# A change to a kernel

A Trainium2 kernel in raw Bass. Each change is traced through the code before it is run; then its result is given, and at the end why.

## The inputs

The reference program's inputs, by name, type and shape:

~~~text
L0_attn_a_u: float32 [16, 256, 128]
L0_attn_a_A_log: float32 [64]
L0_attn_a_D: float32 [128]
L0_attn_a_C_re: float32 [128, 64]
L0_attn_a_C_im: float32 [128, 64]
L0_attn_a_log_dt: float32 [128]
L0_attn_b_W_attn: float32 [768, 128]
L0_attn_b_W_proj: float32 [128, 512]
L0_ffn_Wg: float32 [128, 8]
L0_ffn_bg: float32 [8]
L0_ffn_W1: float32 [8, 128, 256]
L0_ffn_b1: float32 [8, 256]
L0_ffn_W2: float32 [8, 256, 128]
L0_ffn_b2: float32 [8, 128]
~~~

## The kernel

This version passes the check below. Parts that the changes do not touch are left out, as marked.

~~~python
import math
from contextlib import ExitStack
from dataclasses import dataclass
import numpy as np
import concourse.bass as bass
from concourse import mybir
F32 = mybir.dt.float32
F16 = mybir.dt.float16
U32 = mybir.dt.uint32
I32 = mybir.dt.int32
ALU = mybir.AluOpType
ACT = mybir.ActivationFunctionType
AX_X = mybir.AxisListType.X
P = 128
BATCH, SEQ, D = 16, 256, 128
HALVES = SEQ // P
TILES = BATCH * HALVES
STATES = 64
EXPERTS, HIDDEN = 8, 256
HBLK = HIDDEN // P
HEADS, SETS = 16, 4
HD = D // HEADS
# ... lines 23 to 28 stand in the diff
FFN_TILES = 4
FFN_CHUNKS = TILES // FFN_TILES
CH = FFN_TILES * P
QUADS, LANES = 4, 4
SLOT = 32
SCALE = 1.0 / math.sqrt(HD)
PAIRS = SETS // 2
TILE = 3 * BANK
BOTH = None
STEPS_Q = (((0, 0, 0), (1, 0, 0), (2, 1, BOTH)),
# ... lines 39 to 42 left out
STEPS_B = 4 * QUADS
PROBS = 7
KEYS, SWAPPED = SETS, SETS + 1
RDEN_MIN, RDEN_MAX = 1e-15, 1e25
MASKED = -1e38
WSCALE = 64.0
W_MIN, W_MAX, B1_MAX = 2.0 ** -3, 2.0 ** 7, 2.0 ** 13
B2_SCALE = 4.0
COMB = FFN_TILES * EXPERTS
COMB_ROWS = 3 * COMB
# ... lines 53 to 59 stand in the diff
    f = np.arange(SEQ)
    ang = 2.0 * np.pi * np.outer(f, n) / FREQ
    cos, sin = np.cos(ang), -np.sin(ang)
    nyq = np.cos(np.pi * n)
    sin_packed = sin.copy()
    sin_packed[0] = nyq
    forward = np.concatenate([cos, sin_packed])
    cos_last = cos[:P].copy()
    cos_last[0] = nyq
    taps = np.concatenate([cos, sin, cos_last])
    weight = np.full((SEQ, 1), 2.0 / FREQ)
    weight[0] = 1.0 / FREQ
    inverse = np.concatenate([weight * cos, np.concatenate([nyq[None] / FREQ, (weight * sin)[1:]])])
    def by_sample(m):
        return np.ascontiguousarray(m.T.reshape(HALVES, P, m.shape[0]).transpose(1, 0, 2)).astype(np.float32)
    inv = np.ascontiguousarray(inverse.reshape(4, P, SEQ).transpose(1, 0, 2)).astype(np.float32)
    return by_sample(forward), by_sample(taps), inv
def shape_constants():
    forward, taps, inverse = dft_constants()
    k = np.arange(P)[:, None]
    return {
# ... lines 81 to 87 stand in the diff
        "c_expert": np.tile(np.arange(EXPERTS, dtype=np.float32), (P, FFN_TILES, 1)),
    }
def build(nc, dr, out):
    with ExitStack() as ctx:
        build_in(nc, dr, out, ctx)
def build_in(nc, dr, out, ctx):
    def sb(name, shape, dt=F32, of=ctx):
        return of.enter_context(nc.sbuf_tensor(name, shape, dt))
    def sem(name):
        return ctx.enter_context(nc.semaphore(name))
    psum = ctx.enter_context(nc.psum_tensor("psum", [P, 8 * BANK], F32))
    def bank(n):
        return psum[:, n * BANK:(n + 1) * BANK]
    stream = sb("stream", [P, TILES, D])
    mixed = sb("mixed", [P, TILES, D])
    good = sb("good", [P, 2])
    bad = sb("bad", [1, 1], I32)
    bad_weights, bad_scores = sb("bad_weights", [1, 1]), sb("bad_scores", [1, 1])
    widest = sb("widest", [P, 2 * EXPERTS])
    extent = sb("extent", [P, 4])
    extents = sb("extents", [1, 4])
    within = sb("within", [1, 4])
    normed = sb("normed", [P, TILES, D])
    stats = sb("stats", [P, TILES, 6])
    meanvar = sb("meanvar", [P, TILES, 2])
    rstd = sb("rstd", [P, TILES])
# ... lines 114 to 120 stand in the diff
    bg = sb("bg", [P, EXPERTS])
    w1 = sb("w1_parts", [P, 2, EXPERTS, HIDDEN], F16)
    b1 = sb("b1", [P, EXPERTS * HBLK + EXPERTS])
    w2 = sb("w2_parts", [P, 2, EXPERTS * HBLK, D], F16)
    b2, b2_parts = sb("b2", [EXPERTS, D]), sb("b2_parts", [COMB_ROWS, CH], F16)
    eye_half = sb("eye_half", [P, P], F16)
    wqkv = sb("wqkv", [P, (SETS + 2) * D])
    wqkv_parts = sb("wqkv_parts", [P, 2, SETS + 2, D], F16)
    wproj = sb("wproj", [P, SETS, D])
    xt, xt_parts = sb("xt", [P, 2, CH]), sb("xt_parts", [P, 2, 2, CH], F16)
    logits, top = sb("logits", [P, 2, FFN_TILES, EXPERTS]), sb("top", [P, 2, FFN_TILES, 8])
    top_at, top_no = sb("top_at", [P, 2, FFN_TILES, 8], U32), sb("top_no", [P, 2, FFN_TILES, 2])
    gap, wpair = sb("gap", [P, 2, FFN_TILES]), sb("wpair", [P, 2, 2, FFN_TILES])
    pick = sb("pick", [P, 2, 2, FFN_TILES, EXPERTS])
    comb, comb_y = sb("comb", [P, 2, FFN_TILES, EXPERTS]), sb("comb_y", [P, 2, FFN_TILES, EXPERTS])
# ... lines 136 to 153 stand in the diff
        yhat = sb("yhat", [P, 2, 4, BANK], of=own)
    with ExitStack() as own:
        at_x = sb("at_x", [P, 2, 2, SEQ], F16, of=own)
        parts = sb("parts", [P, 2, 2, SETS + 2, SEQ], F16, of=own)
        qstack = sb("qstack", [P, 2, QUADS, SETS, SEQ], F16, of=own)
        kstack = sb("kstack", [P, 2, QUADS, SEQ], F16, of=own)
        vstack = sb("vstack", [P, 2, HALVES, 2 * HD + HEADS * SLOT], of=own)
        with ExitStack() as inner:
            sb("prob_first_steps", [P, 2, TILE], of=inner)
            hidden_first = sb("hidden_first", [P, HRING, HBLK, CH], of=inner)
# ... lines 164 to 172 left out
    with ExitStack() as own:
        hidden_whole = sb("hidden_whole", [P, HRING, HBLK, CH], of=own)
        gen_w1 = sb("gen_w1", [P, EXPERTS, HIDDEN], of=own)
        gen_w2 = sb("gen_w2", [P, EXPERTS * HBLK, D], of=own)
    with ExitStack() as own:
        gen_xt = sb("gen_xt", [P, SEQ], of=own)
        gen_qk = sb("gen_qk", [P, SETS + 1, SEQ], of=own)
        gen_v = sb("gen_v", [P, HALVES, D], of=own)
# ... lines 181 to 188 left out
        o_h = sb("gen_out", [P, SETS * HALVES, HD], of=own)
        gen_tok, gen_rows = sb("gen_out_tokens", [P, SETS * D], of=own), sb("gen_out_rows", [P, SETS * P], of=own)
    BH = BATCH * HEADS
    kept_x = nc.dram_tensor("kept_x", [P, TILES, D], F32, kind="Internal").ap()
    scratch = nc.dram_tensor("qk_parts", [2, ROWS, QUADS, SETS + 2, SEQ], F16, kind="Internal").ap()
    dq = nc.dram_tensor("gen_q", [BH, SETS, HD, SEQ], F32, kind="Internal").ap()
    dk = nc.dram_tensor("gen_k", [BH, HD, SEQ], F32, kind="Internal").ap()
    dv = nc.dram_tensor("gen_v_rows", [BH, SEQ, HD], F32, kind="Internal").ap()
    do = nc.dram_tensor("gen_o", [BH, SETS, SEQ, HD], F32, kind="Internal").ap()
    x_tiles = dr["L0_attn_a_u"].rearrange("b (h p) m -> p (b h) m", p=P)
# ... lines 199 to 210 stand in the diff
        agg: object
        eps: object
        rstd: object
        out: object
    def new_norm(tag):
# ... lines 216 to 224 stand in the diff
        "transformed", "multiplied", "combined", "inverted", "conv_out"))
    xt_up, xt_copied, xt_high, xt_low, logit_up, routed, gap_exp = (sem(n) for n in (
        "xt_up", "xt_copied", "xt_high", "xt_low", "logits_up", "routed", "gap_exp"))
    combt_up, combt_copied, base_up, based = (sem(n) for n in ("comb_t_up", "comb_t_copied", "base_up", "based"))
    hid_up, relued, low_first, low_second, down_up, accum = (sem(n) for n in (
        "hidden_up", "relued", "low_first_half", "low_second_half", "down_up", "accumulated"))
    STEPS = 14
    STACK = 2 * 2 * LANES * 16
    ranged, range_up, counted, count_up, judged = (sem(n) for n in (
        "weight_ranged", "weight_range_up", "counted", "count_up", "judged"))
    zeroed, at_up, at_high, at_low, qkv_up, hi_done, lo_done, v_up, v_copied = (sem(n) for n in (
        "v_zeroed", "at_x_up", "at_x_high", "at_x_low", "qkv_up", "qk_high", "qk_low", "v_up", "v_copied"))
    s_parts = [sem(f"parts_stored{i}") for i in range(2)]
    s_stack = [sem(f"stack_landed{i}") for i in range(2)]
    scored, exped, masked, weighed = (sem(n) for n in (
        "scored", "exped", "masked", "weighed"))
    turned, inverted_den, o_normed, rows_up, in_count, projected, attn_done = (sem(n) for n in (
        "out_turned", "den_inverted", "out_normed", "rows_turned", "range_counted", "projected", "attn_done"))
    g_stream, g_weights = sem("gen_stream_landed"), sem("gen_weights_landed")
    g_pe, g_act, g_dve, g_dma = (sem(n) for n in ("gen_tensor", "gen_scalar", "gen_vector", "gen_dma"))
    l_in, l_p, l_v, l_t, l_a, l_out = (sem(n) for n in (
# ... lines 246 to 269 left out
    def gpsimd_norm_rstd(e, norm, i, t0, n):
        e.wait_ge(norm.agg, i + 1)
        e.tensor_scalar(vareps[:, t0:t0 + n], meanvar[:, t0:t0 + n, 1], EPS, None, ALU.add).then_inc(norm.eps, 1)
# ... lines 273 to 275 left out
    def vector_norm_tiles(e, norm, i, x, t0, n):
        e.wait_ge(norm.rstd, i + 1)
        for t in range(t0, t0 + n):
            last = e.tensor_scalar(normed[:, t, :], x[:, t, :], meanvar[:, t, 0:1], rstd[:, t:t + 1],
                                   ALU.subtract, ALU.mult)
        return last
    def vector_norm_out(e, norm, i, x, t0, n):
        vector_norm_tiles(e, norm, i, x, t0, n).then_inc(norm.out, 1)
    def vector_conv_stats(e, ch):
        e.wait_ge(s_x[ch], 16)
        vector_norm_stats(e, conv_norm, ch, stream, ch * CONV_TILES, CONV_TILES)
    def vector_conv_normed(e, ch):
        vector_norm_out(e, conv_norm, ch, stream, ch * CONV_TILES, CONV_TILES)
    def gpsimd_conv_rstd(e, ch):
        gpsimd_norm_rstd(e, conv_norm, ch, ch * CONV_TILES, CONV_TILES)
    def sync_loads(e):
# ... lines 292 to 312 stand in the diff
         .then_inc(s_expw, 16)
        e.dma_start(expert_no[:], dr["c_expert"]).then_inc(s_expw, 16)
        e.dma_start(b1[:], dr["b1_cols"]).then_inc(s_expw, 16)
        e.dma_start(b2[:], dr["L0_ffn_b2"]).then_inc(s_expw, 16)
        e.dma_start(b2_whole[:], dr["b2_blocks"]).then_inc(s_expw, 16)
        e.dma_start(wqkv[:], dr["w_attn_cols"]).then_inc(s_attw, 16)
        e.dma_start(wproj[:], dr["w_proj_rows"]).then_inc(s_attw, 16)
    def sync_keep(e):
        for ch in range(CONV_CHUNKS):
# ... lines 322 to 398 stand in the diff
            for flat, cut in ((w1_flat, w1), (w2_flat, w2), (qkv_flat, wqkv_parts))]
    def scalar_cut_weights(e):
        for i, (whole, landed) in enumerate(((w1_flat, s_w1), (w2_flat, s_w2))):
            e.wait_ge(landed, 16)
            e.mul(whole, whole, WSCALE).then_inc(scaled, 1)
            e.wait_ge(scaled, i + 1)
            e.copy(CUTS[i][1][0], whole).then_inc(high_cut, 1)
        e.wait_ge(s_attw, ATTW)
        e.mul(qkv_flat, wqkv[:], WSCALE).then_inc(scaled, 1)
        e.wait_ge(scaled, 3)
        e.copy(CUTS[2][1][0], qkv_flat).then_inc(high_cut, 1)
        e.wait_ge(s_expw, EXPW)
        e.mul(b2_parts[:], b2_whole[:], B2_SCALE).then_inc(b2_high, 1)
    def vector_cut_biases(e):
        low = slice(COMB, 2 * COMB)
        e.tensor_copy(eye_half[:], eye[:])
        e.wait_ge(b2_high, 1)
        e.scalar_tensor_tensor(out=b2_parts[low, :], in0=b2_whole[low, :], scalar=B2_SCALE, in1=b2_parts[low, :],
                               op0=ALU.mult, op1=ALU.subtract).then_inc(b2_cut, 1)
    def gpsimd_low_weights(e, n):
        for i, (flat, (high, low)) in enumerate(CUTS):
            share = flat.shape[1] // CONV_CHUNKS
            cols = slice(n * share, (n + 1) * share)
# ... lines 422 to 425 left out
    def tensor_forward(e, ch, pos):
        un = normed[:, ch * CONV_TILES:(ch + 1) * CONV_TILES, :].rearrange("p (b h) m -> p h b m", h=HALVES)
        i = FORWARD_ORDER[pos]
        if pos == 0:
            e.wait_ge(s_forward, 16)
            e.wait_ge(conv_norm.out, ch + 1)
        if ch:
            e.wait_ge(multiplied, 8 * (ch - 1) + 4 * (pos // 2) + 3 + pos % 2)
        for h in range(HALVES):
            last = e.matmul(bank(pos), forward[:, h, i * P:(i + 1) * P], un[:, h], start=(h == 0),
                            stop=(h == HALVES - 1))
        last.then_inc(transformed, 1)
    def vector_products(e, ch):
        for f in range(2):
            re, im = bank(2 * f), bank(2 * f + 1)
# ... lines 441 to 444 left out
            for n, (src, k) in enumerate(((re, f), (im, 2 + f), (re, 2 + f), (im, last_cos))):
                e.tensor_tensor(prod[:, f, n, :].rearrange("p (b m) -> p b m", m=D),
                                src.rearrange("p (b m) -> p b m", m=D),
                                khat[:, k:k + 1, :].to_broadcast([P, CONV_BATCHES, D]), ALU.mult)\
                 .then_inc(multiplied, 1)
    def gpsimd_combine(e, ch):
        s = ch % 2
        if ch >= 2:
            e.wait_ge(inverted, HALVES * (ch - 1))
        for f in range(2):
            e.wait_ge(multiplied, 8 * ch + 4 * f + 2)
            e.tensor_tensor(yhat[:, s, f, :], prod[:, f, 0, :], prod[:, f, 1, :], ALU.subtract).then_inc(combined, 1)
# ... lines 457 to 462 stand in the diff
                e.wait_ge(conv_out, HALVES * (ch - 1) + h + 1)
            for i in range(4):
                last = e.matmul(bank(4 + h), inverse[:, i, h * P:(h + 1) * P], yhat[:, ch % 2, i, :], start=(i == 0),
                                stop=(i == 3))
            last.then_inc(inverted, 1)
    def vector_residual(e, ch):
        for h in range(HALVES):
            e.wait_ge(inverted, HALVES * ch + h + 1)
            half = stream[:, ch * CONV_TILES:(ch + 1) * CONV_TILES, :].rearrange("p (b h) m -> p h b m", h=HALVES)[:, h]
            e.tensor_tensor(half, bank(4 + h).rearrange("p (b m) -> p b m", m=D), half, ALU.add).then_inc(conv_out, 1)
    def bias_bank(m, ch):
        return bank(6) if m is second and ch == 0 else bank(7)
# ... lines 475 to 491 left out
    def tensor_xt(e, m, ch):
# ... lines 493 to 496 left out
        for i in range(FFN_TILES):
            last = e.transpose(bank(6)[:, i * P:(i + 1) * P], normed[:, ch * FFN_TILES + i, :], eye[:])
        last.then_inc(xt_up, 1)
    def scalar_xt(e, m, ch):
# ... lines 501 to 504 left out
        e.copy(xt[:, s, :], bank(6)).then_inc(xt_copied, 1)
        if not m.whole:
            e.copy(xt_parts[:, s, 0, :], bank(6)).then_inc(xt_high, 1)
# ... lines 508 to 522 left out
    def vector_top(e, m, ch):
        n, s = m.at + ch, ch % 2
        e.wait_ge(logit_up, n + 1)
        e.tensor_tensor(logits[:, s], bias_bank(m, ch)[:, 0:FFN_TILES * EXPERTS].rearrange("p (t e) -> p t e", e=EXPERTS),
                        bg[:].rearrange("p (a e) -> p a e", a=1).to_broadcast([P, FFN_TILES, EXPERTS]), ALU.add)\
# ... lines 528 to 537 left out
    def scalar_gap(e, m, ch):
        n, s = m.at + ch, ch % 2
        e.wait_ge(routed, STEPS * n + 4)
        e.activation(gap[:, s, :], gap[:, s, :], ACT.Exp).then_inc(gap_exp, 1)
    def vector_pick(e, m, ch):
# ... lines 543 to 547 left out
        e.tensor_scalar(wpair[:, s, 1, :], gap[:, s, :], 1.0, None, ALU.add).then_inc(routed, 1)
# ... lines 549 to 551 left out
        e.tensor_tensor(wpair[:, s, 1, :], wpair[:, s, 0, :], gap[:, s, :], ALU.mult).then_inc(routed, 1)
        for k in range(2):
            last = e.tensor_tensor(pick[:, s, k], expert_no[:],
                                   top_no[:, s, :, k:k + 1].to_broadcast([P, FFN_TILES, EXPERTS]), ALU.is_equal)
        last.then_inc(routed, 1)
    def vector_comb(e, m, ch):
# ... lines 558 to 560 left out
        for k in range(2):
            last = e.tensor_tensor(pick[:, s, k], pick[:, s, k],
                                   wpair[:, s, k, :].rearrange("p (t a) -> p t a", a=1).to_broadcast(
                                       [P, FFN_TILES, EXPERTS]), ALU.mult)
# ... lines 565 to 568 left out
        e.tensor_tensor(comb[:, s], pick[:, s, 0], pick[:, s, 1], ALU.add).then_inc(routed, 1)
        whole = comb[:, s].rearrange("p t x -> p (t x)")
        e.wait_ge(routed, at + 11)
        e.tensor_copy(comb_parts[:, s, 0:2, :], whole.rearrange("p (a c) -> p a c", a=1).to_broadcast([P, 2, COMB]))\
         .then_inc(routed, 1)
        e.tensor_scalar(comb_y[:, s], comb[:, s], 1.0 if m.whole else 1.0 / WSCALE, None, ALU.mult).then_inc(routed, 1)
# ... lines 575 to 579 left out
    def tensor_comb_t(e, m, ch):
# ... lines 581 to 583 left out
        if m.whole:
            for i in range(FFN_TILES):
                last = e.transpose(bank(6)[0:EXPERTS, i * P:(i + 1) * P], comb[:, s, i, :], eye[:])
        else:
            e.wait_ge(xt_high, n + 1)
            last = e.matmul(bank(6)[0:COMB_ROWS, 0:P], comb_parts[:, s].rearrange("p k c -> p (k c)"), eye_half[:],
                            start=True, stop=True)
        last.then_inc(combt_up, 1)
    def scalar_comb_t(e, m, ch):
# ... lines 593 to 596 left out
        if m.whole:
            e.copy(comb_t[:, s, :], bank(6)[0:EXPERTS, :]).then_inc(combt_copied, 1)
        else:
            e.copy(comb_rows[:, s, :], bank(6)[0:COMB_ROWS, 0:P]).then_inc(combt_copied, 1)
# ... lines 601 to 611 left out
    def vector_base(e, m, ch):
# ... lines 613 to 615 left out
        e.scalar_tensor_tensor(out=m.y[:, t0:t0 + FFN_TILES, :], in0=bias_bank(m, ch).rearrange("p (t m) -> p t m", m=D),
                               scalar=1.0 if m.whole else 1.0 / B2_SCALE, in1=m.x[:, t0:t0 + FFN_TILES, :],
                               op0=ALU.mult, op1=ALU.add).then_inc(based, 1)
    def tensor_up(e, m, ch, ex):
# ... lines 620 to 623 left out
        for k in range(HBLK):
# ... lines 625 to 627 left out
            cols = slice(k * P, (k + 1) * P)
            if m.whole:
                e.matmul(bank(u % 4), m.w1[:, ex, cols], xt[:, s, :], start=True, stop=True).then_inc(hid_up, 1)
            else:
                for n, (w_part, x_part) in enumerate(PRODUCTS):
                    last = e.matmul(bank(u % 4), m.w1[:, w_part, ex, cols], xt_parts[:, s, x_part, :],
                                    start=(n == 0), stop=(n == len(PRODUCTS) - 1))
                last.then_inc(hid_up, 1)
    def scalar_relu(e, m, ch, ex):
        i = (m.at + ch) * EXPERTS + ex
        r = i % HRING
        scale = 1.0 if m.whole else 1.0 / WSCALE
        for k in range(HBLK):
# ... lines 641 to 645 left out
            last = e.activation(m.hidden[:, r, k, :], bank(u % 4), ACT.Relu, scale=scale, bias=bias)
            if not m.whole:
                last = e.activation(m.hidden_parts[:, r, 0, k, :], bank(u % 4), ACT.Relu, scale=scale, bias=bias)
# ... lines 649 to 663 left out
    def tensor_down(e, m, ch, ex):
        i = (m.at + ch) * EXPERTS + ex
        r, to = i % HRING, bank(down_bank(m, i))
# ... lines 667 to 678 left out
        for t in range(FFN_TILES):
            for n, (h_, w_) in enumerate(terms):
# ... lines 681 to 683 left out
    def vector_accumulate(e, m, ch, ex):
# ... lines 685 to 690 left out
        for t in range(FFN_TILES):
            last = e.scalar_tensor_tensor(out=m.y[:, t0 + t, :], in0=bank(down_bank(m, i))[:, t * P:(t + 1) * P],
                                          scalar=comb_y[:, s, t, ex:ex + 1], in1=m.y[:, t0 + t, :], op0=ALU.mult,
                                          op1=ALU.add)
# ... lines 695 to 715 left out
    def vector_range(e, step):
        if step < EXPERTS:
            for n, part in enumerate((w1[:, 0, step, :],
# ... lines 719 to 728 left out
        elif step == EXPERTS + 1:
            e.wait_ge(range_up, 1)
            e.reduce_max(extents[:], bank(7)[0:1, 0:4 * P].rearrange("a (n p) -> a n p", p=P), AX_X).then_inc(ranged, 1)
        elif step == EXPERTS + 2:
# ... lines 733 to 735 left out
            e.scalar_tensor_tensor(out=within[:, 0:3], in0=extents[:, 0:3], scalar=W_MAX * WSCALE, in1=within[:, 0:3],
                                   op0=ALU.is_le, op1=ALU.mult)
# ... lines 738 to 742 left out
    def tensor_range(e):
        e.wait_ge(based, 2 * FFN_CHUNKS)
        e.wait_ge(ranged, EXPERTS + 1)
        for n in range(4):
            last = e.transpose(bank(7)[0:1, n * P:(n + 1) * P], extent[:, n:n + 1], eye[:])
# ... lines 748 to 750 left out
    def tensor_at_x(e, b):
# ... lines 752 to 758 left out
        for h in range(HALVES):
            last = e.transpose(bank(at_bank(b))[:, h * P:(h + 1) * P], normed[:, HALVES * b + h, :], eye[:])
        last.then_inc(at_up, 1)
    def scalar_at_x_high(e, b):
        e.wait_ge(at_up, b + 1)
        e.copy(at_x[:, b % 2, 0, :], bank(at_bank(b))[:, 0:SEQ]).then_inc(at_high, 1)
    def vector_at_x_high(e, b):
        e.wait_ge(at_up, b + 1)
        e.wait_ge(v_up, b - 1)
        e.tensor_copy(at_x[:, b % 2, 0, :], bank(at_bank(b))[:, 0:SEQ]).then_inc(at_high, 1)
    def vector_at_x_low(e, b):
        e.wait_ge(at_high, b + 1)
        e.tensor_tensor(at_x[:, b % 2, 1, :], bank(at_bank(b))[:, 0:SEQ], at_x[:, b % 2, 0, :], ALU.subtract)\
# ... lines 772 to 776 left out
    def tensor_qk(e, b, j):
# ... lines 778 to 788 left out
        to = bank(qkv_bank(b, j))
        for n, g in enumerate(qkv_sets(j)):
            for i, (w_part, x_part) in enumerate(PRODUCTS):
# ... lines 792 to 800 left out
    def qk_source(b, j):
        if j < 2:
            return bank(qkv_bank(b, j)).rearrange("p (g t) -> p g t", t=SEQ)
        return bank(qkv_bank(b, j))[:, 0:SEQ].rearrange("p (a t) -> p a t", a=1).to_broadcast([P, 2, SEQ])
# ... lines 805 to 807 left out
    def vector_qk_high(e, b, j):
# ... lines 809 to 811 left out
        e.tensor_scalar(qk_places(b, j, 0), qk_source(b, j), 1.0 / WSCALE, None, ALU.mult).then_inc(hi_done, 1)
    def vector_qk_low(e, b, j):
        e.wait_ge(hi_done, 3 * b + j + 1)
        high = qk_places(b, j, 0) if j < 2 else parts[:, b % 2, 0, KEYS:KEYS + 1, :].to_broadcast([P, 2, SEQ])
        e.scalar_tensor_tensor(out=qk_places(b, j, 1), in0=qk_source(b, j), scalar=1.0 / WSCALE, in1=high, op0=ALU.mult,
                               op1=ALU.subtract).then_inc(lo_done, 1)
    def sync_stack(e, b):
# ... lines 819 to 828 left out
        for lane in range(LANES):
            rows = scratch[s, 2 * HD * lane:2 * HD * (lane + 1)]
            for twice in range(2):
                at = slice(SLOT * lane + 2 * HD * twice, SLOT * lane + 2 * HD * (twice + 1))
                e.dma_start(qstack[at, s].rearrange("p c g t -> p c (g t)"),
                            rows[:, :, 0:SETS, :].rearrange("p c g t -> p c (g t)")).then_inc(s_stack[s], 16)
                e.dma_start(kstack[at, s], rows[:, :, KEYS + twice, :]).then_inc(s_stack[s], 16)
    def tensor_v(e, b):
# ... lines 837 to 843 left out
        for h in range(HALVES):
            for i, (w_part, x_part) in enumerate(PRODUCTS):
                last = e.matmul(bank(6)[:, h * P:(h + 1) * P], at_x[:, s, x_part, h * P:(h + 1) * P],
# ... lines 847 to 850 left out
    def v_source():
        return bank(6)[:, 0:HALVES * D].rearrange("p (h n d) -> p h n d", n=HEADS, d=HD)
# ... lines 853 to 856 left out
    def vector_v(e, b):
# ... lines 858 to 860 left out
        e.tensor_scalar(v_places(b), v_source(), 1.0 / WSCALE, None, ALU.mult).then_inc(v_copied, 1)
    def step_of(n):
        return n // STEPS_B, n // 4 % QUADS, n % 4
    def tensor_scores(e, n):
# ... lines 865 to 874 left out
        for i, (lane, keys, pair) in enumerate(STEPS_Q[t]):
            at = slice(SLOT * lane, SLOT * (lane + 1))
# ... lines 877 to 883 left out
    def scalar_exp(e, n):
# ... lines 885 to 888 left out
        e.activation(prob[:, n % PROBS, :], psum[:, TILE * (n % 2):TILE * (n % 2 + 1)], ACT.Exp, scale=SCALE)\
# ... lines 890 to 905 left out
    def weights_of(n, lane, keys, pair):
        t, i = next((t, i) for t, banks in enumerate(STEPS_Q) for i, held in enumerate(banks)
# ... lines 908 to 910 left out
    def tensor_weigh(e, n):
# ... lines 912 to 920 left out
        to = bank(7) if keys == 0 else bank(7)[:, SEQ:2 * SEQ]
# ... lines 922 to 926 left out
    def vector_turn(e, t):
        b, c, _ = step_of(4 * t)
        r = t % 2
        e.wait_ge(weighed, 4 * (t + 1))
        e.transpose(o_tok[:, r, :], bank(7)).then_inc(turned, 1)
# ... lines 932 to 935 left out
        e.tensor_tensor(o_norm[:, :, :, HD * c:HD * (c + 1)].rearrange("p i n d -> p n i d"),
                        heads[:, :, :, 0:HD],
                        rden[:, b % 2, c].rearrange("p n (i a) -> p n i a", a=1).to_broadcast(
                            [P, 2 * 2 * LANES, PAIRS, HD]),
                        ALU.mult).then_inc(o_normed, 1)
# ... lines 941 to 946 left out
    def vector_bounds(e, b, upper):
# ... lines 948 to 952 left out
        if upper:
            e.scalar_tensor_tensor(out=in_bounds[:], in0=rd, scalar=RDEN_MAX, in1=in_bounds[:], op0=ALU.is_le,
                                   op1=ALU.mult).then_inc(in_count, 1)
        else:
            e.scalar_tensor_tensor(out=in_bounds[:], in0=rd, scalar=RDEN_MIN, in1=in_bounds[:], op0=ALU.is_ge,
                                   op1=ALU.mult).then_inc(in_count, 1)
    def project_bank(b):
        return bank(6) if b + 1 < BATCH else bank(7)
# ... lines 961 to 978 left out
    def vector_attended(e, b, h):
# ... lines 980 to 983 left out
        e.tensor_tensor(stream[:, tile, :], project_bank(b)[:, h * P:(h + 1) * P], mixed[:, tile, :], ALU.add)\
# ... lines 985 to 988 left out
    def vector_count(e):
        e.wait_ge(count_up, 1)
        e.reduce_sum(good[0:1, 0:1], bank(6)[0:1, 0:P], AX_X).then_inc(counted, 1)
    def tensor_count(e):
        e.wait_ge(combt_copied, 2 * FFN_CHUNKS)
        e.wait_ge(counted, 1)
        e.transpose(bank(6)[0:1, 0:P], good[:, 1:2], eye[:]).then_inc(count_up, 1)
    def vector_judge(e):
        e.wait_ge(counted, 2)
        e.tensor_scalar(bad_scores[:], good[0:1, 0:1], float(P * P) - 0.5, None, ALU.is_lt)\
# ... lines 999 to 1002 left out
    def vector_conv(e):
        vector_conv_normed(e, 1)
        vector_conv_stats(e, 2)
        e.wait_ge(khat_copied, 2)
        for ch in range(CONV_CHUNKS):
            vector_products(e, ch)
            if ch + 2 < CONV_CHUNKS:
                vector_conv_normed(e, ch + 2)
            if ch + 3 < CONV_CHUNKS:
                vector_conv_stats(e, ch + 3)
# ... lines 1013 to 1019 left out
        e.wait_ge(s_expw, EXPW)
# ... lines 1021 to 1027 left out
        for ch in range(CONV_CHUNKS):
            gpsimd_combine(e, ch)
            gpsimd_low_weights(e, ch)
            if ch + 3 < CONV_CHUNKS:
                gpsimd_conv_rstd(e, ch + 3)
            if ch == 1:
                gpsimd_route_rstd(e, first, 0)
            if ch == 3:
                gpsimd_xt_low(e, first, 0)
    def tensor_conv(e):
        for ch in range(CONV_CHUNKS):
            if ch + 1 < CONV_CHUNKS:
# ... lines 1040 to 1045 stand in the diff
                e.wait_ge(s_expw, EXPW)
                tensor_logits(e, first, 0)
            tensor_inverse(e, ch)
    def tensor_route(e, m, ch, ex):
        if ex == 1:
            tensor_xt(e, m, ch)
        elif ex == 2:
            tensor_logits(e, m, ch)
        elif ex == 5:
            tensor_comb_t(e, m, ch)
# ... lines 1056 to 1090 left out
    def tensor_first(e):
        e.wait_ge(low_cut, CONV_CHUNKS)
        e.wait_ge(b2_cut, 1)
        e.wait_ge(s_attw, ATTW)
        for ch in range(FFN_CHUNKS):
# ... lines 1096 to 1126 left out
    def scalar_first(e):
        e.wait_ge(s_expw, EXPW)
# ... lines 1129 to 1131 left out
        for ch in range(FFN_CHUNKS):
# ... lines 1133 to 1150 left out
    def vector_first(e):
        e.wait_ge(low_cut, CONV_CHUNKS)
        e.wait_ge(s_attw, ATTW)
        vector_combine(e, first, 0)
        for ch in range(FFN_CHUNKS):
# ... lines 1156 to 1189 left out
        for ch in range(FFN_CHUNKS):
# ... lines 1191 to 1205 left out
        for ch in range(FFN_CHUNKS):
# ... lines 1207 to 1232 left out
        for ch in range(FFN_CHUNKS):
# ... lines 1234 to 1240 left out
        for ch in range(FFN_CHUNKS):
# ... lines 1242 to 1276 left out
        for ch in range(FFN_CHUNKS):
# ... lines 1278 to 1380 left out
        for ch in range(FFN_CHUNKS):
# ... lines 1382 to 1389 left out
        for ch in range(FFN_CHUNKS):
# ... lines 1391 to 1396 left out
        for ch in range(FFN_CHUNKS):
# ... lines 1398 to 1409 left out
        for ch in range(FFN_CHUNKS):
# ... lines 1411 to 1413 left out
    def sync_general(e):
# ... lines 1415 to 1419 left out
        e.dma_start(gen_masked[:], dr["c_masked"]).then_inc(g_dma, 16)
        for b in range(BATCH):
            heads = slice(b * HEADS, (b + 1) * HEADS)
# ... lines 1423 to 1454 left out
        for ch in range(FFN_CHUNKS):
            sync_store(e, gen_second, ch, s_stored)
        e.wait_ge(s_stored, 2 * 16 * FFN_CHUNKS)
    def tensor_general(e):
# ... lines 1459 to 1461 left out
        for b in range(BATCH):
            if b:
                e.wait_ge(g_dma, 16 + WROTE * b)
            for h in range(HALVES):
                last = e.transpose(psum[:, h * P:(h + 1) * P], normed[:, HALVES * b + h, :], eye[:])
            last.then_inc(g_pe, 1)
            e.wait_ge(g_act, 2 * b + 1)
            for g in range(SETS + 1):
                e.matmul(psum[:, (g + 1) * BANK:(g + 1) * BANK + SEQ], wqkv[:, g * D:(g + 1) * D], gen_xt[:], start=True,
                         stop=True)
            for h in range(HALVES):
                last = e.matmul(psum[:, (6 + h) * BANK:(6 + h) * BANK + D], gen_xt[:, h * P:(h + 1) * P],
                                wqkv[:, (SETS + 1) * D:(SETS + 2) * D], start=True, stop=True)
            last.then_inc(g_pe, 1)
        e.wait_ge(g_dma, 16 + WROTE * BATCH)
        with e.Fori(0, BH) as i:
# ... lines 1478 to 1484 left out
            for g in range(SETS):
                for k in range(HALVES):
                    for h in range(HALVES):
                        at = (SETS + g) * BANK + (k * HALVES + h) * P
                        last = e.transpose(psum[:, at:at + P], weights[:, g * HALVES + h, k * P:(k + 1) * P], eye[:])
# ... lines 1490 to 1499 left out
        for t in range(TILES):
            e.wait_ge(g_dma, 16 + WROTE * BATCH + 16 * HEADS * (t + 1))
            for g in range(SETS):
                last = e.transpose(psum[:, g * P:(g + 1) * P], gen_tok[:, g * D:(g + 1) * D], eye[:])
            last.then_inc(g_pe, 1)
            e.wait_ge(g_act, 2 * BATCH + t + 1)
            for g in range(SETS):
                last = e.matmul(psum[:, BANK:BANK + D], gen_rows[:, g * P:(g + 1) * P], wproj[:, g, :], start=(g == 0),
# ... lines 1508 to 1511 left out
    def scalar_general(e):
        scalar_general_experts(e, gen_first)
        e.wait_ge(accum, GEN)
        for b in range(BATCH):
            e.wait_ge(g_pe, 2 * b + 1)
            e.copy(gen_xt[:], psum[:, 0:SEQ]).then_inc(g_act, 1)
# ... lines 1518 to 1520 left out
            for g in range(SETS + 1):
                e.copy(gen_qk[:, g, :], psum[:, (g + 1) * BANK:(g + 1) * BANK + SEQ])
            for h in range(HALVES):
                last = e.copy(gen_v[:, h, :], psum[:, (6 + h) * BANK:(6 + h) * BANK + D])
            last.then_inc(g_act, 1)
        e.wait_ge(g_dma, 16 + WROTE * BATCH)
        with e.Fori(0, BH) as i:
            e.wait_ge(l_v, i * VN + 3)
            for n in range(SETS * HALVES):
                last = e.activation(weights[:, n, :], raw[:, n // HALVES, n % HALVES, :], ACT.Exp, scale=SCALE,
# ... lines 1531 to 1533 left out
            e.copy(turned_w[:].rearrange("p g n -> p (g n)"), psum[:, SETS * BANK:2 * SETS * BANK]).then_inc(l_a, 1)
        for t in range(TILES):
            e.wait_ge(g_pe, 2 * BATCH + 2 * t + 1)
            e.copy(gen_rows[:], psum[:, 0:SETS * P]).then_inc(g_act, 1)
        e.wait_ge(g_dve, TILES)
        scalar_general_experts(e, gen_second)
    def vector_general(e):
# ... lines 1541 to 1543 left out
        with e.Fori(0, BH) as i:
            e.wait_ge(l_p, i * PEN + 1)
            for g in range(SETS):
                last = e.tensor_tensor(raw[:, g], psum[:, g * BANK:g * BANK + HALVES * SEQ].rearrange(
                    "p (h k) -> p h k", k=SEQ), gen_masked[:], ALU.add)
# ... lines 1549 to 1552 left out
            e.tensor_scalar(shift[:], peak[:], -SCALE, None, ALU.mult).then_inc(l_v, 1)
# ... lines 1554 to 1556 left out
            e.tensor_tensor(weights[:], weights[:], inv_total[:].rearrange("p (n a) -> p n a", a=1).to_broadcast(
                [P, SETS * HALVES, SEQ]), ALU.mult).then_inc(l_v, 1)
            e.wait_ge(l_p, i * PEN + 3)
            e.tensor_copy(o_h[:], psum[:, 0:SETS * HALVES * HD].rearrange("p (n d) -> p n d", d=HD)).then_inc(l_v, 1)
        for t in range(TILES):
            e.wait_ge(g_pe, 2 * BATCH + 2 * t + 2)
            e.tensor_tensor(stream[:, t, :], psum[:, BANK:BANK + D], mixed[:, t, :], ALU.add).then_inc(g_dve, 1)
# ... lines 1564 to 1572 left out
        with e.If(e.value_load(bad[0:1, 0:1], min_val=0, max_val=1)):
            body(e)
    def sync_program(e):
        sync_loads(e)
        sync_keep(e)
        for b in range(BATCH):
            sync_stack(e, b)
        for ch in range(FFN_CHUNKS):
            sync_store(e, second, ch, s_stored)
        unless_good(e, sync_general)
# ... lines 1583 to 1588 stand in the diff
        gpsimd_second(e)
        unless_good(e, gpsimd_general)
    def scalar_program(e):
        scalar_taps(e)
        scalar_cut_weights(e)
        scalar_xt(e, first, 0)
        scalar_gap(e, first, 0)
        scalar_first(e)
        scalar_attention(e)
        scalar_second(e)
# ... lines 1599 to 1611 left out
        tensor_second(e)
        unless_good(e, tensor_general)
    block = ctx.enter_context(nc.Block())
    block.sync(sync_program)
    block.gpsimd(gpsimd_program)
    block.scalar(scalar_program)
    block.vector(vector_program)
    block.tensor(tensor_program)
OUT_SHAPE = (BATCH, SEQ, D)
def kernel(**inputs):
# ... lines 1622 to 1628 stand in the diff
        .reshape(P, SETS, D))
    b2 = np.asarray(inputs["L0_ffn_b2"])
    arrays["b1_cols"] = np.ascontiguousarray(
        np.concatenate([np.asarray(inputs["L0_ffn_b1"]).reshape(EXPERTS * HBLK, P), b2]).T)
    blocks = np.zeros((3, FFN_TILES, EXPERTS, FFN_TILES, D), np.float32)
    for t in range(FFN_TILES):
        blocks[:, t, :, t] = b2
    arrays["b2_blocks"] = blocks.reshape(COMB_ROWS, CH)
    arrays.update(shape_constants())
    nc = bacc.Bacc("TRN2", target_bir_lowering=False, num_devices=1)
    dr = {k: nc.dram_tensor(k, a.shape, mybir.dt.from_np(a.dtype), kind="ExternalInput").ap()
          for k, a in arrays.items()}
    out = nc.dram_tensor("out", OUT_SHAPE, F32, kind="ExternalOutput").ap()
    build(nc, dr, out)
    r = run_bass_kernel_spmd(nc, [arrays], core_ids=[0])
    return r.results[0]["out"]
~~~

## The check

Each version is built for the chip and then run in the instruction-level simulator with its race detector on. The run must end, and the outputs must be finite and agree with the reference within bounds. A version can fail by a data race, a semaphore race, a deadlock, NaN or inf, wrong values, a read of memory that it has not written, or a refusal by the build. The simulator fills memory that was never written with NaN and refuses most reads of bytes that still belong to an earlier tile.

## Change 1, to the kernel above

~~~diff
--- before.py
+++ after.py
@@ -23,6 +23,11 @@
 EPS = 1e-5
 FREQ = 2 * SEQ
 BANK = 512
+QUARTER = 64
+QUARTERS = SEQ // QUARTER
+GROUPS = D // 4
+GRIDS = ((0, 8), (8, 16), (16, 32), (32, 48), (48, 64))
+GPSIMD_GRID = 3
 CONV_BATCHES = 4
 CONV_CHUNKS = BATCH // CONV_BATCHES
 CONV_TILES = CONV_BATCHES * HALVES
@@ -53,7 +58,6 @@
 PRODUCTS = ((0, 0), (0, 1), (1, 0))
 HRING = 4
 LAG = 2
-ERING = 8
 ROWS = 2 * LANES * HD
 def dft_constants():
     n = np.arange(SEQ)
@@ -81,7 +85,6 @@
         "c_forward": forward,
         "c_taps": taps,
         "c_inverse": inverse,
-        "c_ramp": np.tile(np.arange(SEQ, dtype=np.float32), (P, 1)),
         "c_eye": np.eye(P, dtype=np.float32),
         "c_masked": np.stack([np.where(np.arange(SEQ)[None, :] <= k + P * h, 0.0, MASKED) for h in range(HALVES)],
                              axis=1).astype(np.float32),
@@ -114,7 +117,6 @@
     vareps = sb("vareps", [P, TILES])
     minus_half = sb("minus_half", [P, TILES])
     eye = sb("eye", [P, P])
-    ramp = sb("ramp", [P, SEQ])
     in_bounds = sb("in_bounds", [P, P])
     expert_no = sb("expert_no", [P, FFN_TILES, EXPERTS])
     wg = sb("wg", [P, EXPERTS])
@@ -136,18 +138,18 @@
     comb_t = sb("comb_t", [EXPERTS, 2, CH])
     comb_parts, comb_rows = sb("comb_parts", [P, 2, 3, COMB], F16), sb("comb_rows", [COMB_ROWS, 2, P], F16)
     with ExitStack() as own:
-        a_log, c_re = sb("a_log", [P, STATES], of=own), sb("c_re", [P, STATES], of=own)
-        log_dt, skip_d = sb("log_dt", [P, 1], of=own), sb("skip_d", [P, 1], of=own)
+        tap_cols = sb("tap_in", [P, 2 * 2 * GROUPS + QUARTER + 1], of=own)
+        skip_d = sb("skip_d", [1, D], of=own)
         forward = sb("forward", [P, HALVES, 4 * P], of=own)
         taps = sb("taps", [P, HALVES, 5 * P], of=own)
         inverse = sb("inverse", [P, 4, SEQ], of=own)
         w1_whole = sb("w1_whole", [P, EXPERTS, HIDDEN], of=own)
         w2_whole = sb("w2_whole", [P, EXPERTS * HBLK, D], of=own)
         b2_whole = sb("b2_whole", [COMB_ROWS, CH], of=own)
-        neg_a, dt, z = sb("neg_a", [P, STATES], of=own), sb("dt", [P, 1], of=own), sb("z", [P, STATES], of=own)
-        decay = sb("decay", [P, ERING, SEQ], of=own)
-        chain = sb("chain", [P, 2, SEQ], of=own)
-        spread = sb("spread", [P, ERING, P], of=own)
+        neg_a, dt, z = sb("neg_a", [P, 1], of=own), sb("dt", [P, 2 * GROUPS], of=own), sb("z", [P, 2 * GROUPS], of=own)
+        leap = sb("leap", [P, QUARTERS, 2 * GROUPS], of=own)
+        powers = sb("powers", [P, 2 * GROUPS, QUARTER], of=own)
+        weight = sb("weight", [P, 2 * GROUPS, 2, QUARTERS], of=own)
         ktap = sb("ktap", [P, HALVES, D], of=own)
         khat = sb("khat", [P, 5, D], of=own)
         prod = sb("prod", [P, 2, 4, BANK], of=own)
@@ -199,12 +201,12 @@
     out_tiles = out.rearrange("b (h p) m -> p (b h) m", p=P)
     w1_rows = dr["L0_ffn_W1"].rearrange("e d h -> d e h")
     w2_rows = dr["L0_ffn_W2"].rearrange("e (k p) d -> p (e k) d", p=P)
-    s_small, s_forward, s_dft, s_w1, s_w2, s_expw, s_attw = (sem(n) for n in (
-        "landed_small", "landed_forward", "landed_dft", "landed_w1", "landed_w2", "landed_expert_rows",
-        "landed_attn_weights"))
+    s_cols, s_small, s_forward, s_taps, s_inverse, s_w1, s_w2, s_expw, s_attw = (sem(n) for n in (
+        "landed_tap_cols", "landed_small", "landed_forward", "landed_taps", "landed_inverse", "landed_w1", "landed_w2",
+        "landed_expert_rows", "landed_attn_weights"))
     s_x = [sem(f"landed_x{i}") for i in range(CONV_CHUNKS)]
     s_kept, s_stored = sem("kept_x_stored"), sem("out_stored")
-    SMALL, DFT, EXPW, ATTW = 6 * 16, 2 * 16, 6 * 16, 2 * 16
+    SMALL, EXPW, ATTW = 2 * 16, 6 * 16, 2 * 16
     @dataclass
     class Norm:
         stats: object
@@ -216,9 +218,11 @@
         return Norm(*(sem(f"{tag}_{n}") for n in ("bn_stats", "bn_aggr", "var_eps", "rstd", "normed")))
     conv_norm, expert_norm, mixed_norm = new_norm("conv"), new_norm("expert"), new_norm("mixed")
     half_ready = sem("minus_half_set")
-    dt_ready, z_ready, decayed, spread_up, chained, tapped, skip_added = (sem(n) for n in (
-        "neg_a_dt", "z_ready", "decayed", "spread_ready", "chained", "tapped", "skip_added"))
+    dt_ready, z_ready, leaped, weight_zeroed, weight_ready, gridded, gridded_too, powered, tapped = (sem(n) for n in (
+        "neg_a_dt", "z_ready", "leaped", "weight_zeroed", "weight_ready", "gridded", "gridded_by_gpsimd", "powered",
+        "tapped"))
     ktap_copied, khat_up, khat_copied = sem("ktap_copied"), sem("khat_up"), sem("khat_copied")
+    ktap_moved, skip_added = sem("ktap_moved"), sem("skip_added")
     scaled, high_cut, low_cut = (sem(n) for n in ("weights_scaled", "high_cut", "low_cut"))
     b2_high, b2_cut = sem("b2_high_cut"), sem("b2_cut")
     transformed, multiplied, combined, inverted, conv_out = (sem(n) for n in (
@@ -292,21 +296,17 @@
         def load_x(i):
             tiles = slice(i * CONV_TILES, (i + 1) * CONV_TILES)
             e.dma_start(stream[:, tiles, :], x_tiles[:, tiles, :]).then_inc(s_x[i], 16)
-        e.dma_start(a_log[:], dr["L0_attn_a_A_log"].rearrange("(a n) -> a n", a=1).to_broadcast([P, STATES]))\
-         .then_inc(s_small, 16)
-        e.dma_start(log_dt[:], dr["L0_attn_a_log_dt"].rearrange("(p a) -> p a", a=1)).then_inc(s_small, 16)
-        e.dma_start(ramp[:], dr["c_ramp"]).then_inc(s_small, 16)
-        e.dma_start(c_re[:], dr["L0_attn_a_C_re"]).then_inc(s_small, 16)
-        e.dma_start(eye[:], dr["c_eye"]).then_inc(s_small, 16)
-        e.dma_start(skip_d[:], dr["L0_attn_a_D"].rearrange("(p a) -> p a", a=1)).then_inc(s_small, 16)
+        e.dma_start(tap_cols[:], dr["tap_cols"]).then_inc(s_cols, 16)
         load_x(0)
         e.dma_start(forward[:], dr["c_forward"]).then_inc(s_forward, 16)
+        e.dma_start(taps[:], dr["c_taps"]).then_inc(s_taps, 16)
+        e.dma_start(skip_d[:], dr["L0_attn_a_D"].rearrange("(a n) -> a n", a=1)).then_inc(s_small, 16)
+        load_x(1)
+        e.dma_start(eye[:], dr["c_eye"]).then_inc(s_small, 16)
+        e.dma_start(inverse[:], dr["c_inverse"]).then_inc(s_inverse, 16)
+        load_x(2)
         e.dma_start(w1_whole[:], w1_rows).then_inc(s_w1, 16)
-        load_x(1)
         e.dma_start(w2_whole[:], w2_rows).then_inc(s_w2, 16)
-        e.dma_start(taps[:], dr["c_taps"]).then_inc(s_dft, 16)
-        e.dma_start(inverse[:], dr["c_inverse"]).then_inc(s_dft, 16)
-        load_x(2)
         load_x(3)
         e.dma_start(wg[:], dr["L0_ffn_Wg"]).then_inc(s_expw, 16)
         e.dma_start(bg[:], dr["L0_ffn_bg"].rearrange("(a n) -> a n", a=1).to_broadcast([P, EXPERTS]))\
@@ -322,77 +322,90 @@
             tiles = slice(ch * CONV_TILES, (ch + 1) * CONV_TILES)
             e.wait_ge(conv_out, HALVES * (ch + 1))
             e.dma_start(kept_x[:, tiles], stream[:, tiles]).then_inc(s_kept, 16)
-    FORWARD_AT = (26, 34, 42, 50)
+    log_dt, tap_ramp = tap_cols[:, 2 * GROUPS:4 * GROUPS], tap_cols[:, 4 * GROUPS:4 * GROUPS + QUARTER]
     def scalar_taps(e):
-        e.wait_ge(s_small, SMALL)
-        e.activation(neg_a[:], a_log[:], ACT.Exp)
-        e.activation(dt[:], log_dt[:], ACT.Exp).then_inc(dt_ready, 1)
+        e.wait_ge(s_cols, 16)
+        e.activation(neg_a[:], tap_cols[:, 4 * GROUPS + QUARTER:], ACT.Exp)
+        e.activation(dt[:], log_dt, ACT.Exp).then_inc(dt_ready, 1)
         e.wait_ge(z_ready, 1)
-        for n in range(STATES):
-            if n >= ERING and n % 2:
-                e.wait_ge(chained, (n - ERING) // 2 + 1)
-            elif n >= ERING:
-                e.wait_ge(tapped, (n - ERING) // 2 + 1)
-            e.activation(decay[:, n % ERING, :], ramp[:], ACT.Exp, scale=z[:, n:n + 1]).then_inc(decayed, 1)
-        e.wait_ge(tapped, STATES // 2 + 2)
-        for h in range(HALVES):
-            last = e.copy(ktap[:, h, :], bank(6 + h)[:, 0:P])
+        for q in range(QUARTERS):
+            last = e.activation(leap[:, q, :], z[:], ACT.Exp, scale=float(QUARTER * q))
+        last.then_inc(leaped, 1)
+        for i, (lo, hi) in enumerate(GRIDS):
+            if i == GPSIMD_GRID:
+                e.wait_ge(gridded_too, 1)
+            else:
+                e.wait_ge(gridded, i + (i < GPSIMD_GRID))
+            piece = powers[:, lo:hi, :].rearrange("p n l -> p (n l)")
+            e.activation(piece, piece, ACT.Exp).then_inc(powered, 1)
+        e.wait_ge(tapped, 1)
+        for r in range(2):
+            last = e.copy(*ktap_move(1, r))
         last.then_inc(ktap_copied, 1)
         for i, (lo, hi) in enumerate(((0, 4), (4, 5))):
             e.wait_ge(khat_up, i + 1)
-            e.copy(khat[:, lo:hi, :], bank(6 + i)[:, 0:(hi - lo) * P]).then_inc(khat_copied, 1)
+            e.copy(khat[:, lo:hi, :], bank(7 - i)[:, 0:(hi - lo) * P]).then_inc(khat_copied, 1)
+    def ktap_move(s, r):
+        summed = bank(6)[QUARTER * s:QUARTER * (s + 1)].rearrange("p (g s j h r) -> p s r j h g", s=2, j=2, h=HALVES, r=2)
+        placed = ktap[QUARTER * r:QUARTER * (r + 1)].rearrange("p h (s j g) -> p s j h g", s=2, j=2)
+        return placed[:, s], summed[:, s, r]
+    def grid(e, i):
+        lo, hi = GRIDS[i]
+        return e.tensor_tensor(powers[:, lo:hi, :],
+                               z[:, lo:hi].rearrange("p (n a) -> p n a", a=1).to_broadcast([P, hi - lo, QUARTER]),
+                               tap_ramp.rearrange("p (a l) -> p a l", a=1).to_broadcast([P, hi - lo, QUARTER]), ALU.mult)
+    def gpsimd_taps(e):
+        e.memset(weight[:], 0.0).then_inc(weight_zeroed, 1)
+        e.wait_ge(z_ready, 1)
+        grid(e, GPSIMD_GRID).then_inc(gridded_too, 1)
     def vector_taps(e):
         e.wait_ge(dt_ready, 1)
-        e.tensor_scalar(z[:], neg_a[:], dt[:, 0:1], -1.0, ALU.mult, ALU.mult).then_inc(z_ready, 1)
+        e.tensor_scalar(z[:], dt[:], neg_a[:, 0:1], -1.0, ALU.mult, ALU.mult).then_inc(z_ready, 1)
+        e.wait_ge(z_ready, 1)
+        grid(e, 0).then_inc(gridded, 1)
+        grid(e, 1).then_inc(gridded, 1)
+        e.wait_ge(leaped, 1)
+        e.wait_ge(weight_zeroed, 1)
+        for j in range(2):
+            rows = slice(j * STATES, (j + 1) * STATES)
+            last = e.tensor_tensor(weight[rows, :, j, :], leap[rows].rearrange("p q n -> p n q"),
+                                   tap_cols[rows, 0:2 * GROUPS].rearrange("p (n a) -> p n a", a=1).to_broadcast(
+                                       [STATES, 2 * GROUPS, QUARTERS]), ALU.mult)
+        last.then_inc(weight_ready, 1)
+        grid(e, 2).then_inc(gridded, 1)
+        vector_conv_stats(e, 0)
+        grid(e, 4).then_inc(gridded, 1)
+        vector_conv_normed(e, 0)
+        e.wait_ge(tapped, 1)
+        for r in range(2):
+            last = e.tensor_copy(*ktap_move(0, r))
+        last.then_inc(ktap_moved, 1)
         e.wait_ge(s_small, SMALL)
-        for n in range(STATES):
-            r = n % ERING
-            if n == 4:
-                vector_conv_stats(e, 0)
-            if n == 18:
-                vector_conv_normed(e, 0)
-            if n == 40:
-                vector_conv_stats(e, 1)
-            if n % 2:
-                j = n // 2
-                e.wait_ge(decayed, n + 1)
-                if j < 2:
-                    e.tensor_scalar(chain[:, j, :], decay[:, r, :], c_re[:, n:n + 1], None, ALU.mult)\
-                     .then_inc(chained, 1)
-                else:
-                    e.wait_ge(chained, j - 1)
-                    e.scalar_tensor_tensor(out=chain[:, j % 2, :], in0=decay[:, r, :], scalar=c_re[:, n:n + 1],
-                                           in1=chain[:, j % 2, :], op0=ALU.mult, op1=ALU.add).then_inc(chained, 1)
-            else:
-                if n >= ERING:
-                    e.wait_ge(tapped, (n - ERING) // 2 + 1)
-                e.tensor_scalar(spread[:, r, :], eye[:], c_re[:, n:n + 1], None, ALU.mult).then_inc(spread_up, 1)
-        e.wait_ge(chained, STATES // 2)
-        e.tensor_tensor(chain[:, 0, 0:1], chain[:, 0, 0:1], skip_d[:], ALU.add).then_inc(skip_added, 1)
-    def tensor_add_taps(e, rows, columns, first_of_all, final):
-        for h in range(HALVES):
-            last = e.matmul(bank(6 + h)[:, 0:P], rows[:, h * P:(h + 1) * P], columns, start=first_of_all, stop=final)
+        e.wait_ge(ktap_moved, 1)
+        e.wait_ge(ktap_copied, 1)
+        e.tensor_tensor(ktap[0:1, 0, :], ktap[0:1, 0, :], skip_d[:], ALU.add).then_inc(skip_added, 1)
+        vector_conv_stats(e, 1)
+    def tensor_taps(e):
+        e.wait_ge(weight_ready, 1)
+        for g in range(GROUPS):
+            for i, (lo, _) in enumerate(GRIDS):
+                if lo == 2 * g:
+                    e.wait_ge(powered, i + 1)
+            last = e.matmul(bank(6)[:, 16 * g:16 * (g + 1)], powers[:, 2 * g:2 * (g + 1), :].rearrange("p s l -> p (s l)"),
+                            weight[:, 2 * g:2 * (g + 1)].rearrange("p s j q -> p (s j q)"), start=True, stop=True)
         last.then_inc(tapped, 1)
-    def tensor_taps(e):
-        e.wait_ge(s_small, SMALL)
-        for n in range(STATES):
-            if n in FORWARD_AT:
-                tensor_forward(e, 0, FORWARD_AT.index(n))
-            if n % 2 == 0:
-                e.wait_ge(decayed, n + 1)
-                e.wait_ge(spread_up, n // 2 + 1)
-                tensor_add_taps(e, decay[:, n % ERING, :], spread[:, n % ERING, :], n == 0, False)
+        for pos in range(2):
+            tensor_forward(e, 0, pos)
+        e.wait_ge(s_taps, 16)
         e.wait_ge(skip_added, 1)
-        tensor_add_taps(e, chain[:, 1, :], eye[:], False, False)
-        tensor_add_taps(e, chain[:, 0, :], eye[:], False, True)
-        e.wait_ge(s_dft, DFT)
-        e.wait_ge(ktap_copied, 1)
         for i, (lo, hi) in enumerate(((0, 4), (4, 5))):
             for k in range(lo, hi):
                 for h in range(HALVES):
-                    last = e.matmul(bank(6 + i)[:, (k - lo) * P:(k - lo + 1) * P], taps[:, h, k * P:(k + 1) * P],
+                    last = e.matmul(bank(7 - i)[:, (k - lo) * P:(k - lo + 1) * P], taps[:, h, k * P:(k + 1) * P],
                                     ktap[:, h, :], start=(h == 0), stop=(h == HALVES - 1))
             last.then_inc(khat_up, 1)
+        for pos in range(2, 4):
+            tensor_forward(e, 0, pos)
     w1_flat, w2_flat = (w[:].rearrange("p e h -> p (e h)") for w in (w1_whole, w2_whole))
     qkv_flat = mixed[:, TILES - (SETS + 2):TILES, :].rearrange("p t m -> p (t m)")
     CUTS = [(flat, [cut[:, k].rearrange("p e h -> p (e h)") for k in range(2)])
@@ -457,6 +470,8 @@
             e.wait_ge(multiplied, 8 * ch + 4 * f + 4)
             e.tensor_tensor(yhat[:, s, 2 + f, :], prod[:, f, 2, :], prod[:, f, 3, :], ALU.add).then_inc(combined, 1)
     def tensor_inverse(e, ch):
+        if ch == 0:
+            e.wait_ge(s_inverse, 16)
         e.wait_ge(combined, 4 * (ch + 1))
         for h in range(HALVES):
             if ch:
@@ -1040,6 +1055,7 @@
                 for pos in range(4):
                     tensor_forward(e, ch + 1, pos)
             if ch == 2:
+                e.wait_ge(s_small, SMALL)
                 e.wait_ge(khat_copied, 2)
                 tensor_xt(e, first, 0)
             if ch == 3:
@@ -1583,6 +1599,7 @@
     def gpsimd_program(e):
         e.memset(minus_half[:], -0.5).then_inc(half_ready, 1)
         e.wait_ge(half_ready, 1)
+        gpsimd_taps(e)
         gpsimd_conv(e)
         gpsimd_first(e)
         gpsimd_attention(e)
@@ -1622,7 +1639,14 @@
     import concourse.bacc as bacc
     from concourse.bass_utils import run_bass_kernel_spmd
     arrays = {k: np.ascontiguousarray(v) for k, v in inputs.items()
-              if k not in ("L0_attn_b_W_attn", "L0_attn_b_W_proj", "L0_ffn_b1", "L0_attn_a_C_im")}
+              if k not in ("L0_attn_b_W_attn", "L0_attn_b_W_proj", "L0_ffn_b1", "L0_attn_a_C_im",
+                           "L0_attn_a_C_re", "L0_attn_a_A_log", "L0_attn_a_log_dt")}
+    c_re = np.asarray(inputs["L0_attn_a_C_re"]).reshape(2, 2, GROUPS, STATES).transpose(1, 3, 2, 0)
+    log_dt = np.asarray(inputs["L0_attn_a_log_dt"]).reshape(2, 2, 1, GROUPS).transpose(1, 2, 3, 0)
+    arrays["tap_cols"] = np.ascontiguousarray(np.concatenate(
+        [c_re.reshape(P, 2 * GROUPS), np.broadcast_to(log_dt, c_re.shape).reshape(P, 2 * GROUPS),
+         np.tile(np.arange(QUARTER, dtype=np.float32), (P, 1)),
+         np.tile(np.asarray(inputs["L0_attn_a_A_log"]), 2)[:, None]], axis=1))
     arrays["w_attn_cols"] = np.ascontiguousarray(np.asarray(inputs["L0_attn_b_W_attn"]).T)
     arrays["w_proj_rows"] = np.ascontiguousarray(
         np.asarray(inputs["L0_attn_b_W_proj"]).T.reshape(SETS, QUADS, LANES, HD, D).transpose(2, 1, 3, 0, 4)
~~~

### Trace

1. The diff in order.
- Constants: QUARTER 64, QUARTERS 4, GROUPS 32, GRIDS and GPSIMD_GRID 3 are added; ERING, `ramp` and `c_ramp` go.
- First `own` scope: `tap_cols`, `skip_d` [1, D], `neg_a`, `dt`, `z`, `leap`, `powers`, `weight` replace `decay`, `chain`, `spread`.
- Semaphores: s_cols, s_small (SMALL = 32), s_taps and s_inverse replace the old split; new leaped, weight_zeroed, weight_ready, gridded, gridded_too, powered, ktap_moved.
- `sync_loads`: reordered DMAs.
- `scalar_taps`, `gpsimd_taps`, `vector_taps`, `tensor_taps`: rewritten over banks 6 and 7.
- `tensor_inverse` waits for s_inverse; `tensor_conv` waits for s_small at ch 2.
- Host: `tap_cols` is built; three inputs are dropped.

2. Host layout. C_re [128, 64] reshapes to (s, j, g, n), d = 64s + 32j + g, and transposes to (j, n, g, s): row 64j + n, column 2g + s. log_dt becomes (j, 1, g, s), broadcast over n. Widths 64 + 64 + 64 + 1 = 193 equal `2 * 2 * GROUPS + QUARTER + 1`. A_log tiled twice gives row 64j + n. `log_dt` reads columns 64:128, `tap_ramp` 128:192, A_log 192. The slices agree.

3. Arithmetic. `z` = dt * neg_a * -1. `powers[:, n, l]` = exp(z l). `leap[:, q, :]` = exp(64 q z); q = 0 has scale 0.0 and gives 1. `weight[rows, :, j, :]` has shape [64, 64, 4], with the other j block zero from the memset. The matmul for g takes lhsT [128, (s l) = 128] and rhs [128, (s' j q) = 16]. For s = s' the sum over n is the tap at t = 64q + l for channel (s, j, g). g = 0 writes columns 0:16, g = 16 columns 256:272, g = 31 columns 496:512, inside bank 6. Each group has start and stop, so a later start clears bits but no data, as the Trainium skill's PSUM page states. Off-diagonal blocks are finite and unread.

4. `ktap_move`. Column = 16g + 8s + 4j + 2h + r, so q = 2h + r and t = 128h + 64r + l. The destination is `ktap[64r + l, h, 64s + 32j + g]`. Source rows are 64s..64s+63. Both sides are [64, 2, 2, 32] for s, r in {0, 1}. The four moves fill all 128 x 2 x 128 elements, so nothing unwritten reaches the `taps` product. Starts are 0 and 64. The skip is added at `ktap[0:1, 0, :]`, t = 0 for each channel, against `skip_d` [1, 128] on the same partition. That is the old meaning of `chain[:, 0, 0:1]`.

5. Can the grid waits meet the wrong increment? The vector increments gridded after grids 0, 1, 2, 4, values 1 to 4. Scalar waits for i = 0, 1, 2 are 1, 2, 3; i = 3 waits gridded_too 1; i = 4 waits 4 + False = 4. All match. powered runs 1..5; tensor waits at 2g = 0, 8, 16, 32, 48, that is g = 0, 4, 8, 16, 24, each before its first read of that range. Pieces are disjoint: 0:8, 8:16, 16:32, 32:48, 48:64.

6. First readers of the inputs. Scalar waits s_cols 16, vector dt_ready, gpsimd z_ready; each inherits the landing of `tap_cols`. `leap` is waited for by leaped; `weight` is zeroed before the vector writes it (weight_zeroed), and tensor reads after weight_ready, whose increment sits on the second of two in-order vector writes. The vector waits for its own z_ready before reading `z`. gpsimd is fed only SBUF operands, and the vector's pairs of SBUF inputs start at 0/0 or 64/64, one quadrant each.

7. Is there a cycle? Vector: leaped needs only z_ready on scalar. weight_zeroed is the first thing gpsimd does after minus_half. Grid 4 lies behind `vector_conv_stats(e, 0)`, which needs s_x[0], a DMA with no printed wait. `vector_conv_normed(e, 0)` needs rstd 1 from gpsimd, which after z_ready enters `gpsimd_conv`; its opening lines are left out, but the order stats 0, normed 0, stats 1, normed 1, stats 2 is unchanged. tapped needs powered 5, needing gridded 4, ahead of normed 0. Tensor's two forward calls need conv_norm.out 1, issued before the vector's wait for tapped. skip_added needs ktap_copied from scalar, which needs only tapped. No edge runs back.

8. Do scalar and vector collide in bank 6? After tapped 1, scalar reads rows 64:128 (s = 1) and vector rows 0:64 (s = 0). The Trainium skill's PSUM page puts collisions per bank x 32-partition quadrant and found different quadrants of one bank clean. Their ktap writes take columns 64:128 and 0:64 of each half, so they do not overlap. Tensor writes banks 0 and 1 meanwhile.

9. Bank 6 and 7 reuse. The khat groups go to bank 7 (k 0..3) and bank 6 (k = 4), after skip_added, which follows ktap_moved and ktap_copied: both readers of bank 6 are finished. Scalar copies `bank(7 - i)` in the same order. `tensor_xt` on bank 6 at ch 2 waits khat_copied 2, and the later logits in bank 7 follow it.

10. Removed waits. The old tensor s_small wait covered `eye`. The taps no longer use `eye`; the first printed tensor use is `tensor_xt` at ch 2, behind the new s_small 32. `eye_half` is copied by vector, which has waited s_small in `vector_taps`. Two DMAs, skip_d and eye, make 32. `taps` is covered by s_taps and `inverse` by s_inverse at ch 0; `forward` is still covered by s_forward at pos 0.

11. Overlaid memory. Up to `neg_a` the new scope holds 33,028 bytes; `powers` lies at about 34,568..50,952 and `prod` starts near 56,584, `yhat` ends near 89,352 (before 83,468). The later scope puts `vstack` at 34,816..43,264, over `powers`, and `hidden_first` at 55,552..71,936, over the tail of khat and `prod`. Tensor reaches the first hidden matmul after low_cut 4, which gpsimd raises after its last combine, and combine needs the last products that read khat. The `v_zeroed` writer is left out; the bytes there were `decay` and `chain` before and are tap buffers read by tensor before tapped now. Growth net of `ramp` is under 5 KiB, and the attention scope with `prob` (43,264 + 43,008) is already near that height.

12. Weighing. No printed line yields a fault. The riskiest access is the simultaneous read of bank 6 by scalar and vector, closed by the row split `bank(6)[QUARTER * s:QUARTER * (s + 1)]` with s = 1 and s = 0. Next is the hidden writer of vstack. The forecast is a pass.

Verdict before the run: it passes the check (chance of passing: 84 in 100).

### Result

The version passed the check. It also gave the right result on a Trainium2 chip.

## Why change 1 passed

A near version failed with a data race:

~~~text
PsumBankConflict: PSUM bank conflict (core 0): Activation READ(psum) and the earlier DVE READ(psum) both use PSUM bank 6, partitions 0-31, and nothing orders them: the earlier instruction is DVE instruction #32 and engine Activation is only synchronized with DVE instructions through #23.
Prior Instruction I-5413 : DVE TensorCopy wait:S[tapped]>=1 out=[dt.float32@ktap_set:[[256, 64], [32, 2], [128, 2], [1, 32]]] in=[dt.float32@psum_set+3072:[[4096, 64], [2, 4], [16, 32]]] 
Current Instruction I-2483 : ACT TensorCopy wait:S[tapped]>=1 out=[dt.float32@ktap_set+16384:[[256, 64], [32, 2], [128, 2], [1, 32]]] in=[dt.float32@psum_set+3073:[[4096, 64], [2, 4], [16, 32]]] 
~~~

From that version to this one:

~~~diff
--- before.py
+++ after.py
@@ -340,6 +340,6 @@
             e.activation(piece, piece, ACT.Exp).then_inc(powered, 1)
         e.wait_ge(tapped, 1)
-        for s in range(2):
-            last = e.copy(*ktap_move(s, 1))
+        for r in range(2):
+            last = e.copy(*ktap_move(1, r))
         last.then_inc(ktap_copied, 1)
         for i, (lo, hi) in enumerate(((0, 4), (4, 5))):
@@ -378,9 +378,10 @@
         vector_conv_normed(e, 0)
         e.wait_ge(tapped, 1)
-        for s in range(2):
-            last = e.tensor_copy(*ktap_move(s, 0))
+        for r in range(2):
+            last = e.tensor_copy(*ktap_move(0, r))
         last.then_inc(ktap_moved, 1)
         e.wait_ge(s_small, SMALL)
         e.wait_ge(ktap_moved, 1)
+        e.wait_ge(ktap_copied, 1)
         e.tensor_tensor(ktap[0:1, 0, :], ktap[0:1, 0, :], skip_d[:], ALU.add).then_inc(skip_added, 1)
         vector_conv_stats(e, 1)
@@ -397,5 +398,4 @@
             tensor_forward(e, 0, pos)
         e.wait_ge(s_taps, 16)
-        e.wait_ge(ktap_copied, 1)
         e.wait_ge(skip_added, 1)
         for i, (lo, hi) in enumerate(((0, 4), (4, 5))):
~~~

The place most likely to break is the pair of bank 6 readers that `tapped` releases together: the scalar copies and the vector copies, with nothing ordering them.

The rule comes from the message, and the Trainium skill's PSUM page agrees: two engines in one bank and one 32-partition quadrant need an order, even for two reads, while different quadrants do not conflict.

`summed` takes its rows from `bank(6)[QUARTER * s:QUARTER * (s + 1)]`, so the source partitions follow `s`. Vector now runs `ktap_move(0, r)` on partitions 0 to 63, and scalar runs `ktap_move(1, r)` on 64 to 127.

The near version split by `r`, which selects the destination rows. Its `ktap_move(s, 0)` and `ktap_move(s, 1)` both read partitions 0 to 63 at s = 0. The message shows this: inputs `psum_set+3072` and `psum_set+3073`, 64 partitions each, both after `S[tapped]>=1`. Only the ACT output, `ktap_set+16384`, starts at partition 64.

The new split has a cost. Scalar's r = 0 copy writes columns 64 to 127 of `ktap` partition 0, which the `skip_d` add reads. The added `e.wait_ge(ktap_copied, 1)` on vector orders that. It also lets tensor drop its own wait, because `skip_added` now implies both copies.

The trace in hindsight. The forecast was right, and step 8 decided it by splitting the bank 6 rows per engine. Step 9 supplied the order through `skip_added`, but no step noted that scalar's copy writes `ktap` partition 0 ahead of the add.

Step 11 is false in "the bytes there were `decay` and `chain` before": `chain` ended at 43,104 and `vstack` ends at 43,264, so the first 160 bytes of `spread` were there too. Its other sums recount correctly.

Step 11 rested on left-out lines for the writer of `vstack` and the shape of `prob`, and step 7 on the hidden opening of `gpsimd_conv`. The passing run settles these doubts for the check, and the result reports a correct chip run.

To carry over. When a copy out of PSUM is divided between two unordered engines, check that the dividing index separates the source by bank or 32-partition quadrant, not only the destination. Then check that later readers wait for both engines' writes.
